# A change to a kernel

A Trainium2 kernel in Tile for eight cores. Each change is traced through the code before it is run; then its result is given, and at the end why.

## The inputs

From the reference program:

~~~python
kernel_name = 'mk_adj_preln_d4_adj_r2_b913ac'
~~~

The reference program's inputs, by name, type and shape, before any split over the cores:

~~~text
x: bfloat16 [2048, 256]
adj: bfloat16 [2048, 2048]
L0_gnn_Wq: bfloat16 [256, 2048]
L0_gnn_Wk: bfloat16 [256, 2048]
L0_gnn_Wv: bfloat16 [256, 2048]
L0_gnn_Wout: bfloat16 [2048, 256]
L1_gnn_W1: bfloat16 [256, 64]
L1_gnn_W2: bfloat16 [64, 64]
L1_gnn_W3: bfloat16 [256, 64]
L1_gnn_U1: bfloat16 [2, 256, 256]
L1_gnn_U2: bfloat16 [2, 256, 256]
L1_gnn_U3: bfloat16 [2, 256, 256]
L1_gnn_gamma: bfloat16 [256]
L1_gnn_beta: bfloat16 [256]
L2_gnn_W: bfloat16 [256, 256]
L2_gnn_b: bfloat16 [256]
L3_gnn_weight: bfloat16 [256, 256]
~~~

## The kernel

This version passes the check below. Parts that the changes do not touch are left out, as marked.

~~~python
from concourse import bass, mybir
from concourse.masks import make_identity
from concourse.replica_groups import PhysicalAddress, get_dma_mask_from_physical, logical_to_physical_core_id
BF = mybir.dt.bfloat16
F32 = mybir.dt.float32
I32 = mybir.dt.int32
A = mybir.AluOpType
ACT = mybir.ActivationFunctionType
AX = mybir.AxisListType
G8 = [list(range(8))]
N_ITERS = 10
LOG2_RANGE = 14.35
DCOLS = 576
SCORE_LIMIT = 60.0
EDGE_LIMIT = 10.0
def input_shard_spec():
    rows = (("core_a", "core_b", "hbm"), None)
    return {"x": rows, "L0_gnn_Wout": rows}
def kernel(tc, ins, outs):
    nc = tc.nc
    out = outs[0]
    V, S, P, T = nc.vector, nc.scalar, nc.gpsimd, nc.tensor
    class Exchange:
        def __init__(self, dsts, sends, stream=None):
            self.ctx = tc.collective(replica_groups=G8, shared_outs=dsts, sems=sends, stream=stream)
            self.cc = self.ctx.__enter__()
            self.left = list(self.cc.sems)
        def send(self, dst, src, **kw):
            sem = self.left.pop(0)
            inc = self.cc.remote_dma_broadcast_einops(dst, src, remote_sem=sem, **(kw or dict(repeat="R p f -> S p R f")))
            self.cc.wait_inc(sem, inc, acquire=[dst])
            if not self.left:
                self.ctx.__exit__(None, None, None)
    def exchange(dst, src, stream=None, **kw):
        Exchange([dst], 1, stream).send(dst, src, **kw)
    with tc.sbuf_pool(name="keep", bufs=1) as keep, tc.sbuf_pool(name="sm", bufs=4) as sm:
        S.preload_act_table_set("natural_log_exp_and_others")
        pid = nc.sync.partition_id()
        x_sb = keep.tile([128, 2, 256], BF, name="x_sb")
        nc.sync.dma_start(out=x_sb[:], in_=ins["x"].rearrange("(t p) f -> p t f", p=128))
        W = {n: keep.tile([128, 2, 2048], BF, name=n) for n in ("Wq", "Wk", "Wv")}
        def load_w(n, pieces=1):
            w = 2048 // pieces
            for c in range(0, 2048, w):
                nc.sync.dma_start(out=W[n][:, :, c:c + w], in_=ins["L0_gnn_" + n][:, c:c + w].rearrange("(k p) f -> p k f", p=128))
        adj_sb = keep.tile([128, 2, 2048], BF, name="adj_sb")
# ... lines 47 to 50 left out
        def small(name, src):
            t_ = keep.tile(list(src.shape), BF, name=name)
            nc.sync.dma_start(out=t_[:], in_=src)
            return t_
# ... lines 55 to 57 left out
        w3d = keep.tile([128, 2, 2, 64], BF, name="w3d")
        for d in range(2):
            nc.sync.dma_start(out=w3d[:, :, d, :], in_=ins["L1_gnn_W3"].rearrange("(k p) f -> p k f", p=128))
        U = []
        for n in ("U1", "U2", "U3"):
            u = keep.tile([128, 2, 2, 256], BF, name=n)
# ... lines 64 to 70 left out
        ident = keep.tile([128, 128], BF, name="ident")
        make_identity(nc, ident[:])
        ones = keep.tile([128, 1], BF, name="ones")
        V.memset(ones[:], 1.0)
        mhalf = keep.tile([128, 2], F32, name="mhalf")
        V.memset(mhalf[:], -0.5)
        eps = keep.tile([128, 1], F32, name="eps")
        V.memset(eps[:], 1e-5)
        gate = keep.tile([128, 128], BF, name="gate")
        V.memset(gate[:], 0.0)
        zero = keep.tile([128, 512], BF, name="zero")
        V.memset(zero[:], 0.0)
        def stats(src):
            st = sm.tile([128, 6], F32, name="st")
            mv = sm.tile([128, 2], F32, name="mv")
            V.bn_stats(out=st[:], in_=src)
            V.bn_aggr(out=mv[:], in_=st[:])
            return mv
        def rstd_of(mv):
            rs = sm.tile([128, 1], F32, name="rs")
            S.activation(rs[:], mv[:, 1:2], ACT.Ln, bias=eps[:])
            S.activation(rs[:], rs[:], ACT.Exp, scale=-0.5)
            return rs
        def scaled_rows(dst, src, mv, rs):
            V.tensor_scalar(out=dst, in0=src, scalar1=mv[:, 0:1], scalar2=rs[:], op0=A.subtract, op1=A.mult)
        def relu_s(out, in_):
            S.activation(out, in_, ACT.Relu)
        def relu_v(out, in_):
            V.tensor_scalar(out=out, in0=in_, scalar1=0.0, scalar2=None, op0=A.max)
        def centre_relu(dst, src, mv):
            V.tensor_scalar(out=dst, in0=src, scalar1=mv[:, 0:1], scalar2=0.0, op0=A.subtract, op1=A.max)
        def transp(ps, src):
            for k in range(2):
                T.transpose(ps[:, k, :], src[:, k * 128:(k + 1) * 128], ident[:])
        psend = keep.tile([128, 2, 8, 256], BF, name="psend")
        precv = keep.tile([128, 2, 8, 256], BF, name="precv")
        adjT = keep.tile([128, 16, 256], BF, name="adjT")
        cs_send = keep.tile([128, 8, 5], F32, name="cs_send")
        cs_recv = keep.tile([128, 8, 5], F32, name="cs_recv")
        deg = keep.tile([128, 2], F32, name="deg")
        w12d = keep.tile([128, 2, 2, 64], BF, name="w12d")
        l2wT = keep.tile([128, 2, 256], BF, name="l2wT")
        with tc.sbuf_pool(name="att", bufs=1) as att, tc.sbuf_pool(name="attw", bufs=3) as attw, \
                tc.psum_pool(name="pst", bufs=2) as pst, tc.psum_pool(name="pacc", bufs=4) as pacc:
            g_own = att.tile([128, 2, 16, 128], BF, name="g_own")
            g_all = att.tile([128, 2, 8, 16, 128], BF, name="g_all")
            qT = att.tile([128, 2, 2048], BF, name="qT")
            kT = att.tile([128, 2, 2048], BF, name="kT")
            vT = att.tile([128, 2, 2048], BF, name="vT")
            vp = att.tile([128, 16, 258], BF, name="vp")
# ... lines 121 to 123 left out
            ps = pst.tile([128, 512], F32, name="warm", tag="st")
            for _ in range(9):
                T.matmul(ps[:], lhsT=gate[:], rhs=zero[:], start=True, stop=True)
            h0 = keep.tile([128, 2, 256], BF, name="h0")
            hT = keep.tile([128, 2, 256], BF, name="hT")
# ... lines 129 to 132 left out
            for t in range(2):
                ps = pacc.tile([128, 2, 128], BF, name="h0ps", tag="acc")
                transp(ps, h0[:, t, :])
                (relu_v if t else relu_s)(hT[:, :, t * 128:(t + 1) * 128], ps[:])
            def project(name, dst, dc, jq, *engs):
                ps = pst.tile([128, 4, 256], F32, name="qkv", tag="st")
                for jj in range(4):
                    j = jq * 4 + jj
                    for kc in range(2):
                        T.matmul(ps[:, jj, :], lhsT=W[name][:, kc, j * 256 + dc * 128: j * 256 + dc * 128 + 128],
                                 rhs=hT[:, kc, :], start=(kc == 0), stop=(kc == 1))
                w = 4 // len(engs)
                for i, eng in enumerate(engs):
                    eng(out=dst[:, dc, :].rearrange("d (i j) -> d j i", j=8)[:, jq * 4 + i * w:jq * 4 + i * w + w, :], in_=ps[:, i * w:i * w + w, :])
            def turn(t, mh):
                ps = pacc.tile([128, 8, 128], BF, name="adjps", tag="acc")
                for m in range(8):
                    mc = mh * 8 + m
                    T.transpose(ps[:, m, :], adj_sb[:, t, mc * 128:(mc + 1) * 128], ident[:])
                V.tensor_copy(out=adjT[:, mh * 8:(mh + 1) * 8, t * 128:(t + 1) * 128], in_=ps[:])
                return ps[:]
            def columns(t, mh):
                return adjT[:, mh * 8:(mh + 1) * 8, t * 128:(t + 1) * 128]
            def exp_edges(src):
                ex = attw.tile([128, 8, 128], BF, name="ex", bufs=2)
                S.activation(ex[:], src, ACT.Exp, scale=2.0)
                return ex
            def edge_mask(t, mh):
                msk = attw.tile([128, 8, 128], BF, name="msk", bufs=2)
                V.tensor_scalar(out=msk[:], in0=columns(t, mh), scalar1=0.0, scalar2=None, op0=A.not_equal)
                return msk
            def send_edges(t, mh, ex, msk):
                gp = g_own[:, t, mh * 8:(mh + 1) * 8, :]
                V.tensor_tensor(out=gp, in0=ex[:], in1=msk[:], op=A.mult)
                exchange(g_all[:, t, :, mh * 8:(mh + 1) * 8, :], gp, repeat="R p m c -> S p R m c")
            def edges(t, mh):
                send_edges(t, mh, exp_edges(columns(t, mh)), edge_mask(t, mh))
# ... lines 170 to 187 left out
            def value_rows(mq):
                ps = pst.tile([128, 4, 256], F32, name="vps", tag="st")
                for mm in range(4):
                    mc = mq * 4 + mm
                    for dc in range(2):
                        T.matmul(ps[:, mm, :], lhsT=vT[:, dc, mc * 128:(mc + 1) * 128], rhs=wout[:, dc, :], start=(dc == 0), stop=(dc == 1))
                (scopy, vcopy)[mq % 2](out=vp[:, mq * 4:mq * 4 + 4, 0:256], in_=ps[:])
            for mq in range(3):
                value_rows(mq)
            w1T = keep.tile([64, 256], BF, name="w1T")
            ps = pacc.tile([64, 2, 128], BF, name="w1ps", tag="acc")
            for k in range(2):
                T.transpose(ps[:, k, :], w1[:, k, :], ident[:])
            V.tensor_copy(out=w1T[:], in_=ps[:].rearrange("p k f -> p (k f)"))
            for t in range(2):
                ps = pacc.tile([128, 2, 128], BF, name="l2ps", tag="acc")
# ... lines 204 to 206 left out
            ps = pacc.tile([128, 2, 64], F32, name="w12ps", tag="acc")
# ... lines 208 to 211 left out
            parts = sm.tile([128, 8], F32, name="parts", bufs=1)
            most = sm.tile([128, 3], BF, name="most", bufs=1)
            cs = sm.tile([128, 16], F32, name="cs", bufs=1)
            deg4 = sm.tile([128, 2, 2], F32, name="deg4", bufs=1)
            def largest(i):
                V.tensor_reduce(out=parts[:, i:i + 1], in_=adj_sb[:, i // 2, i % 2 * 1024:i % 2 * 1024 + 1024], axis=AX.X, op=A.max, apply_absolute_value=True)
            def column_sums(i):
                V.tensor_reduce(out=cs[:, i * 4:i * 4 + 4], in_=adjT[:, i * 4:i * 4 + 4, :], axis=AX.X, op=A.add)
            def row_sums(t):
                for c in range(2):
                    V.tensor_scalar(out=vT[:, 0, 0:1024], in0=adj_sb[:, t, c * 1024:c * 1024 + 1024], scalar1=1.0, scalar2=0.0, op0=A.mult, op1=A.add, accum_out=deg4[:, t, c:c + 1])
            def degrees():
                V.tensor_tensor(out=deg[:], in0=deg4[:, :, 0], in1=deg4[:, :, 1], op=A.add)
            def send_rows(hf):
                exchange(precv[:, hf], psend[:, hf], rearrange="R p S f -> S p R f")
            def send_sums():
                V.tensor_reduce(out=parts[:, 4:5], in_=parts[:, 0:4], axis=AX.X, op=A.max)
                P.tensor_copy(out=cs_send[:, :, 0:2], in_=cs[:].rearrange("p (r t) -> p r t", t=2))
                for r in range(8):
                    P.tensor_copy(out=cs_send[:, r, 2:5], in_=parts[:, 4:7])
                exchange(cs_recv[:], cs_send[:], rearrange="R p S t -> S p R t")
            bound = keep.tile([1, 4], F32, name="bound")
            flag = keep.tile([1, 1], I32, name="flag")
            def square(src, w, i):
                dc, c = i // 2, slice(i % 2 * 1024, i % 2 * 1024 + 1024)
                S.activation(w[:, dc, c], src[:, dc, c], ACT.Square)
            def fold(w, i):
                if i == 0:
                    V.tensor_tensor(out=w[:, 0, :], in0=w[:, 0, :], in1=w[:, 1, :], op=A.add)
                else:
                    for m in (1024, 512):
                        V.tensor_tensor(out=w[:, 0, 0:m], in0=w[:, 0, 0:m], in1=w[:, 0, m:2 * m], op=A.add)
            def score_maxima():
                ps = pst.tile([128, 8], F32, name="nrm", tag="st")
                for i, n in enumerate(("Wq", "Wk")):
                    for c in range(4):
                        T.matmul(ps[:, i * 4 + c:i * 4 + c + 1], lhsT=W[n][:, 0, c * 128:(c + 1) * 128], rhs=ones[:], start=True, stop=True)
                V.tensor_reduce(out=parts[:, 5:7], in_=ps[:].rearrange("p (i c) -> p i c", c=4), axis=AX.X, op=A.max)
            def chip_maxima():
                am = sm.tile([128, 3], F32, name="am1")
                V.tensor_reduce(out=am[:], in_=cs_recv[:, :, 2:5].rearrange("p r i -> p i r"), axis=AX.X, op=A.max)
                V.tensor_copy(out=most[:, 0:2], in_=am[:, 1:3])
                V.tensor_scalar(out=most[:, 2:3], in0=am[:, 0:1], scalar1=EDGE_LIMIT, scalar2=0.0, op0=A.is_le, op1=A.is_equal)
            def score_bound():
                ps = pst.tile([1, 3, 128], BF, name="nrmT", tag="st")
                for i in range(3):
                    T.transpose(ps[:, i, :], most[:, i:i + 1], ident[:])
                V.tensor_reduce(out=bound[:, 0:3], in_=ps[:], axis=AX.X, op=A.max)
            def score_flag():
                V.tensor_tensor(out=bound[:, 3:4], in0=bound[:, 0:1], in1=bound[:, 1:2], op=A.mult)
                V.tensor_scalar(out=bound[:, 3:4], in0=bound[:, 3:4], scalar1=(16.0 * SCORE_LIMIT) ** 2, scalar2=None, op0=A.is_le)
                V.scalar_tensor_tensor(out=bound[:, 3:4], in0=bound[:, 2:3], scalar=0.0, in1=bound[:, 3:4], op0=A.is_equal, op1=A.mult)
                V.tensor_scalar(out=flag[:], in0=bound[:, 3:4], scalar1=0.0, scalar2=None, op0=A.is_equal)
            def normalise(acc, dst, on_act):
                rc = sm.tile([128, 1], F32, name="rc")
                V.tensor_scalar(out=rc[:], in0=acc[:, 256:257], scalar1=1e-30, scalar2=None, op0=A.max)
                V.reciprocal(out=rc[:], in_=rc[:])
                if on_act:
                    S.activation(dst, acc[:, 0:256], ACT.Copy, scale=rc[:])
                else:
                    V.tensor_scalar(out=dst, in0=acc[:, 0:256], scalar1=rc[:], scalar2=None, op0=A.mult)
            def scores(i):
                b, kp = i // 8, i % 8
                hf, r0 = b // 2, (b % 2) * 4
                st = pst.tile([128, 2, 512], F32, name="st", tag="st")
                for kk_ in range(2):
                    kc = kp * 2 + kk_
                    for dc in range(2):
                        T.matmul(st[:, kk_, :], lhsT=kT[:, dc, kc * 128:(kc + 1) * 128],
                                 rhs=qT[:, dc, :].rearrange("d (r h c) -> d h r c", h=2, c=128)[:, hf, r0:r0 + 4, :], start=(dc == 0), stop=(dc == 1))
                es = attw.tile([128, 2, 512], BF, name="es")
                S.activation(es[:], st[:], ACT.Exp, scale=1.0 / 16.0)
                eg = attw.tile([128, 2, 512], BF, name="eg")
                V.tensor_tensor(out=eg[:].rearrange("p k (r c) -> p k r c", r=4), in0=es[:].rearrange("p k (r c) -> p k r c", r=4),
                                in1=g_all[:, hf, r0:r0 + 4, kp * 2:kp * 2 + 2, :].rearrange("p r k c -> p k r c"), op=A.mult)
                return eg
            accs = {}
            raw = att.tile([128, 4, 257], F32, name="raw")
            def finish(b):
                hf, r0 = b // 2, (b % 2) * 4
                rc = sm.tile([128, 4], F32, name="rc4")
                V.tensor_scalar(out=rc[:], in0=raw[:, :, 256], scalar1=1e-30, scalar2=None, op0=A.max)
                V.reciprocal(out=rc[:], in_=rc[:])
                for q in range(4):
                    P.tensor_scalar(out=psend[:, hf, r0 + q, :], in0=raw[:, q, 0:256], scalar1=rc[:, q:q + 1], scalar2=None, op0=A.mult)
            def values(i, eg):
                b, kp = i // 8, i % 8
                hf, r0 = b // 2, (b % 2) * 4
                if kp == 0:
                    for q in range(4):
                        accs[q] = pacc.tile([128, 257], F32, name="acc", tag="acc")
                if kp < 7:
                    order = [(kk_, q) for kk_ in range(2) for q in range(4)]
                else:
                    order = [(kk_, q) for q in range(4) for kk_ in range(2)]
                for kk_, q in order:
                    kc = kp * 2 + kk_
                    T.matmul(accs[q][:], lhsT=eg[:, kk_, q * 128:(q + 1) * 128], rhs=vp[:, kc, 0:257], start=(kc == 0), stop=(kc == 15))
                    if kc == 15 and b == 3:
                        normalise(accs[q], psend[:, hf, r0 + q, :], q < 3)
                    elif kc == 15:
                        (S.copy if q % 2 else V.tensor_copy)(out=raw[:, q, :], in_=accs[q][:])
            def exact(r, hf):
# ... lines 315 to 320 left out
                mx = sm.tile([128, 2], F32, name="mx")
                for c in range(2):
                    st = pst.tile([128, 1024], F32, name="sx", tag="st")
# ... lines 324 to 334 left out
                nm = sm.tile([128, 1], F32, name="nm")
                V.tensor_reduce(out=nm[:], in_=mx[:], axis=AX.X, op=A.max, negate=True)
                for c in range(2):
                    S.activation(prob[:, c * 1024:(c + 1) * 1024], sts[c][:], ACT.Exp, bias=nm[:])
                V.tensor_tensor(out=prob, in0=prob, in1=msk, op=A.mult)
                acc = pacc.tile([128, 257], F32, name="xacc", tag="acc")
                for c in range(2):
                    ps = pst.tile([128, 8, 128], BF, name="xps", tag="st")
                    for k in range(8):
                        T.transpose(ps[:, k, :], prob[:, (c * 8 + k) * 128:(c * 8 + k + 1) * 128], ident[:])
                    V.tensor_copy(out=probT[:, c * 1024:(c + 1) * 1024], in_=ps[:].rearrange("p k q -> p (k q)"))
                for kc in range(16):
                    T.matmul(acc[:], lhsT=probT[:, kc * 128:(kc + 1) * 128], rhs=vp[:, kc, 0:257], start=(kc == 0), stop=(kc == 15))
                normalise(acc, psend[:, hf, bass.ds(r, 1), :].rearrange("p o f -> p (o f)"), False)
            rsr, csr, dis2, dis3 = (keep.tile([128, 2], F32, name=n) for n in ("rsr", "csr", "dis2", "dis3"))
            scalars = []
            def node_scalars():
                rsum = sm.tile([128, 2], F32, name="rsum")
                V.tensor_scalar(out=rsum[:], in0=deg[:], scalar1=1.0, scalar2=None, op0=A.add)
                V.tensor_scalar(out=rsr[:], in0=rsum[:], scalar1=1e-12, scalar2=None, op0=A.max)
                V.reciprocal(out=rsr[:], in_=rsr[:])
                V.tensor_reduce(out=csr[:], in_=cs_recv[:, :, 0:2].rearrange("p r t -> p t r"), axis=AX.X, op=A.add)
                V.tensor_scalar(out=csr[:], in0=csr[:], scalar1=1.0, scalar2=1e-12, op0=A.add, op1=A.max)
                V.reciprocal(out=csr[:], in_=csr[:])
                V.tensor_scalar(out=dis2[:], in0=deg[:], scalar1=1e-8, scalar2=None, op0=A.add)
                P.tensor_tensor(out=dis2[:], in0=dis2[:], in1=mhalf[:], op=A.pow)
                z3 = sm.tile([128, 2], F32, name="z3")
                V.tensor_scalar(out=z3[:], in0=rsum[:], scalar1=0.0, scalar2=None, op0=A.is_equal)
                V.tensor_tensor(out=dis3[:], in0=rsum[:], in1=z3[:], op=A.add)
                P.tensor_tensor(out=dis3[:], in0=dis3[:], in1=mhalf[:], op=A.pow)
                V.tensor_scalar(out=z3[:], in0=z3[:], scalar1=-1.0, scalar2=1.0, op0=A.mult, op1=A.add)
                scalars.append(z3)
            def node_scalars_end():
                V.tensor_tensor(out=dis3[:], in0=dis3[:], in1=scalars.pop()[:], op=A.mult)
            side = {}
            def during(i, f, *args):
                side.setdefault(i, []).append((f, args))
            for i in range(2):
                during(i, edges, 1, i)
            for i in range(4):
                during(2 + i, square, qT, W["Wq"], i)
                during(9 + i, square, kT, W["Wk"], i)
                during(2 + i, largest, i)
                during(9 + i, column_sums, i)
            for i in range(2):
                during(6 + i, fold, W["Wq"], i)
                during(13 + i, fold, W["Wk"], i)
            during(15, score_maxima)
            during(17, send_sums)
            during(19, row_sums, 0)
            during(20, row_sums, 1)
            during(21, degrees)
            during(23, node_scalars)
            during(25, chip_maxima)
            during(26, score_bound)
            during(28, score_flag)
            during(29, node_scalars_end)
            during(18, send_rows, 0)
            for b in range(3):
                during(8 * b + 8, finish, b)
            egs = {0: scores(0), 1: scores(1)}
            for i in range(32):
                values(i, egs.pop(i))
                if i + 2 < 32:
                    egs[i + 2] = scores(i + 2)
                for f, args in side.get(i, ()):
                    f(*args)
            ps = pst.tile([128, 512], F32, name="warm", tag="st")
            for _ in range(5):
                T.matmul(ps[:], lhsT=gate[:], rhs=zero[:], start=True, stop=True)
            manual.__exit__(None, None, None)
            unsafe = nc.values_load(flag[0:1, 0:1], min_val=0, max_val=1)
            with tc.If(unsafe > 0):
                with tc.For_i(0, 8, 1) as r:
                    for hf in range(2):
                        exact(r, hf)
# ... lines 411 to 413 left out
        with tc.sbuf_pool(name="l1", bufs=1) as l1, tc.psum_pool(name="pb", bufs=4) as pb:
            x1 = l1.tile([128, 2, 256], F32, name="x1")
            x1b = l1.tile([128, 2, 256], F32, name="x1b")
            h1 = l1.tile([128, 2, 256], BF, name="h1")
            Zacc = l1.tile([128, 2, 256], F32, name="Zacc")
            TT = l1.tile([128, 2, 256], BF, name="TT")
            ys = l1.tile([128, 2, 512], BF, name="ys")
            recv1 = l1.tile([128, 2, 8, 512], BF, name="recv1")
            kk = [l1.tile([128, 128], BF, name="kk%d" % i) for i in range(2)]
            rk = [l1.tile([128, 8, 128], BF, name="rk%d" % i) for i in range(2)]
            rx = [l1.tile([128, 2, 8, 258], BF, name="rx%d" % i) for i in range(2)]
            for r_ in rx:
                P.memset(r_[:, :, :, 256:258], 1.0)
            q = [l1.tile([128, 256], BF, name="q%d" % i) for i in range(2)]
            def warm(count):
                ps = pb.tile([128, 512], F32, name="warm", tag="b")
                for _ in range(count):
                    T.matmul(ps[:], lhsT=gate[:], rhs=zero[:], start=True, stop=True)
            def transposed(src, name, copy):
                ps = pb.tile([128, 2, 128], BF, name="tps", tag="b")
                transp(ps, src)
                dst = l1.tile([128, 2, 128], BF, name=name, tag=name, bufs=2)
                copy(dst[:], ps[:])
                return dst
            def kq(ex, srcT, t, step):
                ps = pb.tile([128, 2, 128], F32, name="kqps", tag="b")
                for i, w in ((1, w3d), (0, w12d)):
                    for kc in range(2):
                        T.matmul(ps[:, i, :], lhsT=w[:, kc].rearrange("p d f -> p (d f)"), rhs=srcT[:, kc, :], start=(kc == 0), stop=(kc == 1))
                half = slice(t * 64, t * 64 + 64)
                V.tensor_copy(out=kk[step][half, :], in_=ps[half, 1, :])
                ex.send(rk[step][half], kk[step][half])
                S.copy(out=q[step][:, t * 128:(t + 1) * 128], in_=ps[:, 0, :])
            class Nucleus:
                def __init__(self, step):
                    self.step = step
                    self.e = [l1.tile([128, 2048], BF, name="e%d" % n, tag="e%d" % n) for n in range(2)]
                    self.jv = l1.tile([128, 2048], BF, name="jv", tag="jv")
                    self.ja = l1.tile([128, 2048 - DCOLS], BF, name="ja", tag="ja")
                    self.em = [l1.tile([128, 2048], BF, name="em%d" % n, tag="em%d" % n) for n in range(2)]
                    self.at = [l1.tile([128, 16, 128], BF, name="at%d" % n, tag="at%d" % n) for n in range(2)]
                    self.xo, self.lg, self.mx, self.zz = {}, {}, {}, {}
                    self.tt, self.thr, self.st = [None, None], [None, None], {}
                def logits(self, n, t):
                    lg = self.lg[n, t] = pb.tile([128, 1024], F32, name="ps", tag="b")
                    for rh in range(2):
                        T.matmul(lg[:, rh * 512:(rh + 1) * 512], lhsT=q[self.step][t * 64:(t + 1) * 64, n * 128:(n + 1) * 128],
                                 rhs=rk[self.step][t * 64:(t + 1) * 64, rh * 4:(rh + 1) * 4, :], start=True, stop=True)
                def largest(self, n, t):
                    if n not in self.mx:
                        self.mx[n] = sm.tile([128, 2], F32, name="mx")
                    V.tensor_reduce(out=self.mx[n][:, t:t + 1], in_=self.lg[n, t][:], axis=AX.X, op=A.max)
                def exponents(self, n):
                    nm = sm.tile([128, 1], F32, name="nm")
                    V.tensor_reduce(out=nm[:], in_=self.mx[n][:], axis=AX.X, op=A.max, negate=True)
                    self.zz[n] = sm.tile([128, 3], F32, name="zz")
                    for i, (c0, c1) in enumerate(((0, DCOLS), (DCOLS, 1024), (1024, 2048))):
                        S.activation(self.e[n][:, c0:c1], self.lg[n, c0 // 1024][:, c0 % 1024:(c1 - 1) % 1024 + 1], ACT.Exp, bias=nm[:], accum_out=self.zz[n][:, i:i + 1])
                def begin(self, n):
                    zz = self.zz[n]
                    z, zr = (sm.tile([128, 1], F32, name=nm_) for nm_ in ("z", "zr"))
                    V.tensor_tensor(out=zr[:], in0=zz[:, 1:2], in1=zz[:, 2:3], op=A.add)
                    V.tensor_tensor(out=z[:], in0=zr[:], in1=zz[:, 0:1], op=A.add)
                    self.tt[n] = sm.tile([128, 1], F32, name="tt")
                    V.tensor_scalar(out=self.tt[n][:], in0=z[:], scalar1=0.0999 / 2048.0 * 2.0 ** (LOG2_RANGE / 2), scalar2=None, op0=A.mult)
                    self.thr[n] = sm.tile([128, 1], F32, name="thr")
                    V.scalar_tensor_tensor(out=self.thr[n][:], in0=z[:], scalar=0.9, in1=zr[:], op0=A.mult, op1=A.subtract)
                def launch(self, n, k):
                    t, e, ja = self.tt[n], self.e[n], self.ja
                    f, cn, h, d, td = (sm.tile([128, 1], F32, name=nm_) for nm_ in ("f", "cn", "h", "d", "td"))
                    S.activation(ja[:], e[:, DCOLS:2048], ACT.Relu, bias=t[:], scale=-1.0, accum_out=h[:])
                    V.tensor_scalar(out=self.jv[:, DCOLS:2048], in0=e[:, DCOLS:2048], scalar1=t[:], scalar2=0.0, op0=A.is_le, op1=A.add, accum_out=cn[:])
                    V.scalar_tensor_tensor(out=self.jv[:, 0:DCOLS], in0=e[:, 0:DCOLS], scalar=t[:], in1=e[:, 0:DCOLS], op0=A.is_gt, op1=A.mult, accum_out=f[:])
                    up = 2.0 ** (LOG2_RANGE / 2 ** (k + 1)) if k < N_ITERS else 1.0
                    dn = 1.0 / up if k < N_ITERS else 2.0 ** (-LOG2_RANGE / 2 ** k)
                    P.tensor_scalar(out=d[:], in0=t[:], scalar1=up - dn, scalar2=None, op0=A.mult)
                    P.tensor_scalar(out=td[:], in0=t[:], scalar1=dn, scalar2=None, op0=A.mult)
                    self.st[n] = (f, cn, h, d, td)
                def update(self, n):
                    f, cn, h, d, td = self.st[n]
                    m, c1 = (sm.tile([128, 1], F32, name=nm_) for nm_ in ("m", "c1"))
                    P.tensor_scalar(out=c1[:], in0=cn[:], scalar1=self.tt[n][:], scalar2=self.thr[n][:], op0=A.mult, op1=A.add)
                    P.tensor_scalar(out=m[:], in0=f[:], scalar1=h[:], scalar2=c1[:], op0=A.add, op1=A.is_ge)
                    self.tt[n] = sm.tile([128, 1], F32, name="tt")
                    P.tensor_scalar(out=self.tt[n][:], in0=m[:], scalar1=d[:], scalar2=td[:], op0=A.mult, op1=A.add)
# ... lines 499 to 511 left out
                def mask(self, n):
                    halves = [slice(c, c + 1024) for c in (0, 1024)]
                    for c in halves:
                        V.tensor_scalar(out=self.jv[:, c], in0=self.e[n][:, c], scalar1=self.tt[n][:], scalar2=None, op0=A.is_gt)
                    for c in halves:
                        V.tensor_tensor(out=self.em[n][:, c], in0=self.e[n][:, c], in1=self.jv[:, c], op=A.mult)
                def turn(self, n, hh):
                    ps = pb.tile([128, 8, 128], BF, name="ps", tag="b")
                    for c in range(8):
                        T.transpose(ps[:, c, :], self.em[n][:, (hh * 8 + c) * 128:(hh * 8 + c + 1) * 128], ident[:])
                    at = self.at[n]
                    for c in (0, 4):
                        (V.tensor_copy if n == 1 and hh == 1 else S.copy)(out=at[:, hh * 8 + c:hh * 8 + c + 4, :], in_=ps[:, c:c + 4, :])
                def product(self, n, t):
                    if t == 0:
                        self.xo[n] = pb.tile([128, 258], F32, name="xo", tag="b")
                    for r in range(8):
                        T.matmul(self.xo[n][:, 0:257], lhsT=self.at[n][:, t * 8 + r, :], rhs=rx[self.step][:, t, r, 0:257],
                                 start=(t == 0 and r == 0), stop=(t == 1 and r == 7))
                def mass(self, n):
                    mass = sm.tile([128, 1], F32, name="mass")
                    V.reciprocal(out=mass[:], in_=self.xo[n][:, 256:257])
                    return self.xo[n][:, 0:256], mass
            def spmm(rcv, own, w, manual=False):
                pss = [pb.tile([128, w], F32, name="spmm", tag="b") for _ in range(2)]
                for t in range(2):
                    for n in range(2):
                        if t == 0 and own is not None:
                            T.matmul(pss[n][:], lhsT=ident[:], rhs=own(n), start=True, stop=False)
                        for r in range(8):
                            T.matmul(pss[n][:], lhsT=adjT[:, r * 2 + t, n * 128:(n + 1) * 128], rhs=rcv(t, r),
                                     start=(own is None and t == 0 and r == 0), stop=(t == 1 and r == 7))
                return pss
            with tc.manual_schedule(engines=everything):
                ex = Exchange([rk[0][:]], 2, "k")
                warm(5)
                xps = []
                for t in range(2):
                    ps = pb.tile([128, 256], F32, name="x1ps", tag="b")
                    T.matmul(ps[:], lhsT=ident[:], rhs=x_sb[:, t, :], start=True, stop=False)
                    for r in range(8):
                        T.matmul(ps[:], lhsT=ident[:], rhs=precv[:, t, r, :], start=False, stop=(r == 7))
                    xps.append(ps)
                warm(4)
                mvs = [stats(xps[t][:]) for t in range(2)]
                rss = [rstd_of(mv) for mv in mvs]
# ... lines 558 to 560 left out
                for t in range(2):
                    h1T.append(transposed(h1[:, t, :], "hT0", relu_s))
                for t in range(2):
                    kq(ex, h1T[t], t, 0)
# ... lines 565 to 577 left out
            def s_times_h1():
                sums[0] = spmm(lambda t, r: rx[0][:, t, r, 0:256], lambda n: h1[:, n, :], 256)
            def h1_rows():
                for n in range(2):
                    S.copy(out=TT[:, n, :], in_=sums[0][n][:])
            def h1_turn():
                for n in range(2):
                    TTt[n] = transposed(TT[:, n, :], "TTt", V.tensor_copy)
            def h1_weights(n):
                for ui, sc in ((0, rsr), (1, csr)):
                    ps = pb.tile([128, 512], F32, name="ps", tag="b")
                    for kc in range(2):
                        T.matmul(ps[:], lhsT=TTt[n][:, kc, :], rhs=U[ui][:, kc].rearrange("p s f -> p (s f)"), start=(kc == 0), stop=(kc == 1))
                    TTt[n, ui] = ps
            def h1_scaled(n, ui):
                ps, sc = TTt[n, ui], (rsr, csr)[ui]
                S.activation(ys[:, n, ui * 256:(ui + 1) * 256], ps[:, 256:512], ACT.Copy, scale=sc[:, n:n + 1])
                prev = h1 if ui == 0 else Zacc
                V.scalar_tensor_tensor(out=Zacc[:, n, :], in0=ps[:, 0:256], scalar=sc[:, n:n + 1], in1=prev[:, n, :], op0=A.mult, op1=A.add)
            def h1_send(n):
                exs[0].send(recv1[:, n], ys[:, n, :])
# ... lines 599 to 601 left out
            def s_times_ys():
                sums[1] = spmm(lambda t, r: recv1[:, t, r, :], lambda n: ys[:, n, :], 512)
            def ys_rows(n, ui):
                sc = (rsr, csr)[ui]
                V.scalar_tensor_tensor(out=Zacc[:, n, :], in0=sums[1][n][:, ui * 256:(ui + 1) * 256], scalar=sc[:, n:n + 1], in1=Zacc[:, n, :], op0=A.mult, op1=A.add)
# ... lines 607 to 610 left out
            xa1 = l1.tile([128, 2, 256], BF, name="xa1")
            xu = l1.tile([128, 2, 256], BF, name="xu")
            with tc.manual_schedule(engines=everything):
# ... lines 614 to 617 left out
                def scaled(n):
                    xo, mass = step0.mass(n)
                    V.tensor_scalar(out=xa1[:, n, :], in0=xo, scalar1=mass[:], scalar2=None, op0=A.mult)
                def rows_turned(n):
                    if n == 0:
                        small["t"] = pb.tile([128, 2, 4, 256], BF, name="small", tag="b")
                        small["f"] = pb.tile([128, 2, 512], F32, name="fold", tag="b")
                    tps = small["t"][:, n, 0, :].rearrange("p (k c) -> p k c", k=2)
                    transp(tps, xa1[:, n, :])
                    xT = l1.tile([128, 2, 128], BF, name="xT", tag="xT", bufs=2)
                    S.copy(out=xT[:], in_=tps)
                    return xT
                def keys(n, xT):
                    kps = small["t"][:, n, 2:4, :].bitcast(F32)
                    for i, w in ((1, w3d), (0, w12d)):
                        for kc in range(2):
                            T.matmul(kps[:, i, :], lhsT=w[:, kc].rearrange("p d f -> p (d f)"), rhs=xT[:, kc, :], start=(kc == 0), stop=(kc == 1))
                    half = slice(n * 64, n * 64 + 64)
                    S.copy(out=kk[1][half, :], in_=kps[half, 1, :])
                    ex.send(rk[1][half], kk[1][half])
                    return kps
                def queries(n, kps):
                    (V.tensor_copy if n else S.copy)(out=q[1][:, n * 128:(n + 1) * 128], in_=kps[:, 0, :])
                def fold_u3(n, xT):
                    ps = small["f"][:, n, :]
                    for kc in range(2):
                        T.matmul(ps, lhsT=xT[:, kc, :], rhs=U[2][:, kc].rearrange("p s f -> p (s f)"), start=(kc == 0), stop=(kc == 1))
                    S.copy(out=xu[:, n, :], in_=ps[:, 256:512])
# ... lines 646 to 683 left out
                for n in range(2):
                    P.tensor_tensor(out=x1b[:, n, :], in0=x1[:, n, :], in1=bet[:], op=A.add)
            Y = l1.tile([128, 2, 256], F32, name="Y")
            x2 = l1.tile([128, 2, 256], F32, name="x2")
            x2b = l1.tile([128, 2, 256], F32, name="x2b")
            x3 = l1.tile([128, 2, 256], F32, name="x3")
            x4 = l1.tile([128, 2, 256], BF, name="x4")
            snd = {i: l1.tile([128, 2, 256], BF, name="snd%d" % i) for i in (2, 3)}
            rcv = {i: l1.tile([128, 2, 8, 256], BF, name="rcv%d" % i) for i in (2, 3)}
            og = l1.tile([128, 2, 8, 256], BF, name="og")
            V.memset(og[:], 0.0)
            def centred(src, dis, n):
                mv = stats(src)
                rs = rstd_of(mv)
                P.tensor_tensor(out=rs[:], in0=rs[:], in1=dis[:, n:n + 1], op=A.mult)
                c = l1.tile([128, 256], BF, name="c", tag="c", bufs=2)
                centre_relu(c[:], src, mv)
                return c, rs
            def conv(ex, i, n, c, rs, wT):
                cT = transposed(c, "cT", S.copy)
                ps = pb.tile([128, 256], F32, name="ps", tag="b")
                for kc in range(2):
                    T.matmul(ps[:], lhsT=cT[:, kc, :], rhs=wT[:, kc, :], start=(kc == 0), stop=(kc == 1))
                S.activation(snd[i][:, n, :], ps[:], ACT.Copy, scale=rs[:])
                ex.send(rcv[i][:, n], snd[i][:, n, :])
            with tc.manual_schedule(engines=everything):
# ... lines 710 to 713 left out
                def bn(key, src):
                    stat[key] = sm.tile([128, 6], F32, name="st")
                    V.bn_stats(out=stat[key][:], in_=src)
                def moments(key):
                    mv = sm.tile([128, 2], F32, name="mv")
                    V.bn_aggr(out=mv[:], in_=stat[key][:])
                    stat[key] = mv
                    return rstd_of(mv)
                def y_rows(n):
                    xo, mass = step1.mass(n)
                    V.scalar_tensor_tensor(out=Y[:, n, :], in0=xo, scalar=mass[:], in1=Zacc[:, n, :], op0=A.mult, op1=A.add)
                def y_moments(n):
                    norm[n] = moments(("y", n))
                def y_scaled(n):
                    V.scalar_tensor_tensor(out=Y[:, n, :], in0=Y[:, n, :], scalar=stat["y", n][:, 0:1], in1=gam[:], op0=A.subtract, op1=A.mult)
                def x2_rows(n):
                    V.scalar_tensor_tensor(out=x2[:, n, :], in0=Y[:, n, :], scalar=norm[n][:], in1=x1b[:, n, :], op0=A.mult, op1=A.add)
                def x2_moments(n):
                    rs = moments(("x", n))
                    P.tensor_tensor(out=rs[:], in0=rs[:], in1=dis2[:, n:n + 1], op=A.mult)
                    return rs
                def x2_centred(n):
                    c = l1.tile([128, 256], BF, name="c", tag="c", bufs=2)
                    centre_relu(c[:], x2[:, n, :], stat["x", n])
                    return c
# ... lines 739 to 770 left out
                for n in range(2):
                    P.tensor_tensor(out=x2b[:, n, :], in0=x2[:, n, :], in1=l2b[:], op=A.add)
                warm(3)
                pss = spmm(lambda t, r: rcv[2][:, t, r, :], None, 256)
                ex = Exchange([rcv[3][:]], 2, "x")
                for n in range(2):
                    V.scalar_tensor_tensor(out=x3[:, n, :], in0=pss[n][:], scalar=dis2[:, n:n + 1], in1=x2b[:, n, :], op0=A.mult, op1=A.add)
                    warm(2)
                    conv(ex, 3, n, *centred(x3[:, n, :], dis3, n), l3w)
                warm(5)
                pss = spmm(lambda t, r: rcv[3][:, t, r, :], lambda n: snd[3][:, n, :], 256)
                for n in range(2):
                    tmp = l1.tile([128, 256], F32, name="tmp3", tag="tmp3", bufs=2)
                    S.activation(tmp[:], pss[n][:], ACT.Relu, scale=dis3[:, n:n + 1])
                    V.tensor_tensor(out=x4[:, n, :], in0=tmp[:], in1=x3[:, n, :], op=A.add)
            pieces = [(n, slice(c, c + 64)) for n in range(2) for c in (0, 64)]
            with tc.collective(replica_groups=G8, shared_outs=[og[:]], sems=4, stream="k") as cc:
                for arm in tc.SwitchCoreId([mybir.EngineType.Pool]):
                    rank = arm.logical % 8
                    chip = [logical_to_physical_core_id(arm.logical - rank + r, arm.node_id_4, trn_type="TRN2") for r in range(8)]
                    target = PhysicalAddress.from_phys(chip[0], node_id=arm.node_id_4)
                    masks = [get_dma_mask_from_physical(c, chip[0]) for c in chip]
                    for i, (n, half) in enumerate(pieces):
                        cc.remote_dma(og[half, n, rank, :], x4[half, n, :], remote_sem=cc.sems[i], pid=target.pnc, routing_id=target.rid,
                                      dma_engine_mask=masks[rank])
                    if rank == 0:
                        for i, (n, half) in enumerate(pieces):
                            cc.wait_inc(cc.sems[i], sum(bin(m).count("1") for m in masks), acquire=[og[half, n]])
            for n, half in pieces:
                nc.sync.dma_start(out=out.rearrange("(r t p) f -> t p r f", r=8, t=2)[n, half], in_=og[half, n])
~~~

## The check

Each version is built for the chip and then run in the instruction-level simulator with its race detector on. The run must end, and the outputs must be finite and agree with the reference within bounds. A version can fail by a data race, a semaphore race, a deadlock, NaN or inf, wrong values, a read of memory that it has not written, or a refusal by the build. The simulator fills memory that was never written with NaN and refuses most reads of bytes that still belong to an earlier tile. Tile gives a tile its slot at its first write; tiles of one tag take their slots in the order in which the code first writes them, while other ready work may be reordered; a deadlock over slots is found when the kernel is built. The race detector takes semaphore waits and drains, with what follows from them, as order. Queue order serves between TensorE's matmuls and transposes, except in the row-tile case below; on another engine it does not order a compute instruction's write after an earlier compute instruction's read, whatever the distance. It also counts as data races, when nothing orders them, two engines on one PSUM bank and 32-partition quadrant, reads included; two matmuls from different row tiles of one tiling mode into one bank and quadrant; and two Pool instructions in which different Q7 cores both read or both write the same 16 partitions, the cores being counted from each operand's start partition. A wait on an engine's compute instruction covers its earlier compute instructions. Most reads of SBUF or PSUM bytes last written under another tensor's name are refused, padding included.

## Change 1, to the kernel above

~~~diff
--- before.py
+++ after.py
@@ -108,6 +108,7 @@
         cs_send = keep.tile([128, 8, 5], F32, name="cs_send")
         cs_recv = keep.tile([128, 8, 5], F32, name="cs_recv")
         deg = keep.tile([128, 2], F32, name="deg")
+        og = keep.tile([128, 2, 8, 256], BF, name="og")
         w12d = keep.tile([128, 2, 2, 64], BF, name="w12d")
         l2wT = keep.tile([128, 2, 256], BF, name="l2wT")
         with tc.sbuf_pool(name="att", bufs=1) as att, tc.sbuf_pool(name="attw", bufs=3) as attw, \
@@ -210,7 +211,8 @@
             for d in range(2):
                 V.tensor_copy(out=w12d[:, :, d, :], in_=ps[:])
             parts = sm.tile([128, 8], F32, name="parts", bufs=1)
-            most = sm.tile([128, 3], BF, name="most", bufs=1)
+            most = sm.tile([128, 3], F32, name="most", bufs=1)
+            most_row = sm.tile([1, 384], F32, name="most_row", bufs=1)
             cs = sm.tile([128, 16], F32, name="cs", bufs=1)
             deg4 = sm.tile([128, 2, 2], F32, name="deg4", bufs=1)
             def largest(i):
@@ -252,16 +254,14 @@
                 V.tensor_reduce(out=am[:], in_=cs_recv[:, :, 2:5].rearrange("p r i -> p i r"), axis=AX.X, op=A.max)
                 V.tensor_copy(out=most[:, 0:2], in_=am[:, 1:3])
                 V.tensor_scalar(out=most[:, 2:3], in0=am[:, 0:1], scalar1=EDGE_LIMIT, scalar2=0.0, op0=A.is_le, op1=A.is_equal)
+                nc.sync.dma_start(out=most_row[:], in_=most[:])
             def score_bound():
-                ps = pst.tile([1, 3, 128], BF, name="nrmT", tag="st")
-                for i in range(3):
-                    T.transpose(ps[:, i, :], most[:, i:i + 1], ident[:])
-                V.tensor_reduce(out=bound[:, 0:3], in_=ps[:], axis=AX.X, op=A.max)
-            def score_flag():
-                V.tensor_tensor(out=bound[:, 3:4], in0=bound[:, 0:1], in1=bound[:, 1:2], op=A.mult)
-                V.tensor_scalar(out=bound[:, 3:4], in0=bound[:, 3:4], scalar1=(16.0 * SCORE_LIMIT) ** 2, scalar2=None, op0=A.is_le)
-                V.scalar_tensor_tensor(out=bound[:, 3:4], in0=bound[:, 2:3], scalar=0.0, in1=bound[:, 3:4], op0=A.is_equal, op1=A.mult)
-                V.tensor_scalar(out=flag[:], in0=bound[:, 3:4], scalar1=0.0, scalar2=None, op0=A.is_equal)
+                V.tensor_reduce(out=bound[:, 0:3], in_=most_row[:].rearrange("o (p i) -> o i p", i=3), axis=AX.X, op=A.max)
+                P.tensor_tensor(out=bound[:, 3:4], in0=bound[:, 0:1], in1=bound[:, 1:2], op=A.mult)
+                P.tensor_scalar(out=bound[:, 3:4], in0=bound[:, 3:4], scalar1=(16.0 * SCORE_LIMIT) ** 2, scalar2=None, op0=A.is_le)
+                P.tensor_scalar(out=bound[:, 2:3], in0=bound[:, 2:3], scalar1=0.0, scalar2=None, op0=A.is_equal)
+                P.tensor_tensor(out=bound[:, 3:4], in0=bound[:, 2:3], in1=bound[:, 3:4], op=A.mult)
+                P.tensor_scalar(out=flag[:], in0=bound[:, 3:4], scalar1=0.0, scalar2=None, op0=A.is_equal)
             def normalise(acc, dst, on_act):
                 rc = sm.tile([128, 1], F32, name="rc")
                 V.tensor_scalar(out=rc[:], in0=acc[:, 256:257], scalar1=1e-30, scalar2=None, op0=A.max)
@@ -348,24 +348,22 @@
                 normalise(acc, psend[:, hf, bass.ds(r, 1), :].rearrange("p o f -> p (o f)"), False)
             rsr, csr, dis2, dis3 = (keep.tile([128, 2], F32, name=n) for n in ("rsr", "csr", "dis2", "dis3"))
             scalars = []
-            def node_scalars():
-                rsum = sm.tile([128, 2], F32, name="rsum")
-                V.tensor_scalar(out=rsum[:], in0=deg[:], scalar1=1.0, scalar2=None, op0=A.add)
-                V.tensor_scalar(out=rsr[:], in0=rsum[:], scalar1=1e-12, scalar2=None, op0=A.max)
-                V.reciprocal(out=rsr[:], in_=rsr[:])
+            rsum, z3 = (sm.tile([128, 2], F32, name=n, bufs=1) for n in ("rsum", "z3"))
+            def node_sums():
+                P.tensor_scalar(out=rsum[:], in0=deg[:], scalar1=1.0, scalar2=None, op0=A.add)
+                P.tensor_scalar(out=rsr[:], in0=rsum[:], scalar1=1e-12, scalar2=None, op0=A.max)
                 V.tensor_reduce(out=csr[:], in_=cs_recv[:, :, 0:2].rearrange("p r t -> p t r"), axis=AX.X, op=A.add)
                 V.tensor_scalar(out=csr[:], in0=csr[:], scalar1=1.0, scalar2=1e-12, op0=A.add, op1=A.max)
+                P.tensor_scalar(out=dis2[:], in0=deg[:], scalar1=1e-8, scalar2=None, op0=A.add)
+                P.tensor_tensor(out=dis2[:], in0=dis2[:], in1=mhalf[:], op=A.pow)
+                P.tensor_scalar(out=z3[:], in0=rsum[:], scalar1=0.0, scalar2=None, op0=A.is_equal)
+                P.tensor_tensor(out=dis3[:], in0=rsum[:], in1=z3[:], op=A.add)
+                P.tensor_tensor(out=dis3[:], in0=dis3[:], in1=mhalf[:], op=A.pow)
+                P.tensor_scalar(out=z3[:], in0=z3[:], scalar1=-1.0, scalar2=1.0, op0=A.mult, op1=A.add)
+                P.tensor_tensor(out=dis3[:], in0=dis3[:], in1=z3[:], op=A.mult)
+            def node_scalars():
+                V.reciprocal(out=rsr[:], in_=rsr[:])
                 V.reciprocal(out=csr[:], in_=csr[:])
-                V.tensor_scalar(out=dis2[:], in0=deg[:], scalar1=1e-8, scalar2=None, op0=A.add)
-                P.tensor_tensor(out=dis2[:], in0=dis2[:], in1=mhalf[:], op=A.pow)
-                z3 = sm.tile([128, 2], F32, name="z3")
-                V.tensor_scalar(out=z3[:], in0=rsum[:], scalar1=0.0, scalar2=None, op0=A.is_equal)
-                V.tensor_tensor(out=dis3[:], in0=rsum[:], in1=z3[:], op=A.add)
-                P.tensor_tensor(out=dis3[:], in0=dis3[:], in1=mhalf[:], op=A.pow)
-                V.tensor_scalar(out=z3[:], in0=z3[:], scalar1=-1.0, scalar2=1.0, op0=A.mult, op1=A.add)
-                scalars.append(z3)
-            def node_scalars_end():
-                V.tensor_tensor(out=dis3[:], in0=dis3[:], in1=scalars.pop()[:], op=A.mult)
             side = {}
             def during(i, f, *args):
                 side.setdefault(i, []).append((f, args))
@@ -373,25 +371,24 @@
                 during(i, edges, 1, i)
             for i in range(4):
                 during(2 + i, square, qT, W["Wq"], i)
-                during(9 + i, square, kT, W["Wk"], i)
+                during(8 + i, square, kT, W["Wk"], i)
                 during(2 + i, largest, i)
-                during(9 + i, column_sums, i)
+                during((10, 11, 16, 17)[i], column_sums, i)
             for i in range(2):
-                during(6 + i, fold, W["Wq"], i)
-                during(13 + i, fold, W["Wk"], i)
-            during(15, score_maxima)
-            during(17, send_sums)
-            during(19, row_sums, 0)
-            during(20, row_sums, 1)
-            during(21, degrees)
-            during(23, node_scalars)
-            during(25, chip_maxima)
-            during(26, score_bound)
-            during(28, score_flag)
-            during(29, node_scalars_end)
-            during(18, send_rows, 0)
+                during(8 + i, fold, W["Wq"], i)
+                during(12 + i, fold, W["Wk"], i)
+                during(20 + i, row_sums, i)
+            during(18, score_maxima)
+            during(19, send_sums)
+            during(19, send_rows, 0)
+            during(24, degrees)
+            during(24, node_sums)
+            during(25, node_scalars)
+            during(22, chip_maxima)
+            during(25, score_bound)
             for b in range(3):
                 during(8 * b + 8, finish, b)
+            during(3, P.memset, og[:], 0.0)
             egs = {0: scores(0), 1: scores(1)}
             for i in range(32):
                 values(i, egs.pop(i))
@@ -544,9 +541,9 @@
                 return pss
             with tc.manual_schedule(engines=everything):
                 ex = Exchange([rk[0][:]], 2, "k")
-                warm(5)
                 xps = []
                 for t in range(2):
+                    warm(5 - 3 * t)
                     ps = pb.tile([128, 256], F32, name="x1ps", tag="b")
                     T.matmul(ps[:], lhsT=ident[:], rhs=x_sb[:, t, :], start=True, stop=False)
                     for r in range(8):
@@ -690,8 +687,6 @@
             x4 = l1.tile([128, 2, 256], BF, name="x4")
             snd = {i: l1.tile([128, 2, 256], BF, name="snd%d" % i) for i in (2, 3)}
             rcv = {i: l1.tile([128, 2, 8, 256], BF, name="rcv%d" % i) for i in (2, 3)}
-            og = l1.tile([128, 2, 8, 256], BF, name="og")
-            V.memset(og[:], 0.0)
             def centred(src, dis, n):
                 mv = stats(src)
                 rs = rstd_of(mv)
~~~

### Trace

1. Hunks in order.
   - `og`, [128,2,8,256] BF, moves from pool `l1` to pool `keep`.
   - `most` becomes F32, and a new `most_row` [1,384] F32 enters `sm` with `bufs=1`.
   - `chip_maxima` gains a DMA from `most` to `most_row`.
   - `score_bound` drops its PSUM tile `nrmT` (tag `st`) and three transposes, and absorbs `score_flag` on Pool.
   - `node_scalars` splits into `node_sums` (mostly Pool) and two reciprocals; `rsum` and `z3` get one buffer each.
   - The `during` table is retimed, and `P.memset` of `og` runs at trip 3.
   - `warm(5)` becomes `warm(5 - 3 * t)` inside the loop over `t`.
   - The old `og` tile and its Vector memset go.

2. `og` and space. Does 8192 B per partition fit in `keep` while the attention pools are open? `keep` spans the kernel, and `att` and `attw` are nested in it. `l1` opens only after they close, so the old place did not add to this phase. A total is needed, in bytes per partition, small tiles padded to 32.

3. `keep`, printed tiles only.
   - `x_sb` 1024, three `W` 24576, `adj_sb` 8192, `w3d` 512, three `U` 6144: 40448.
   - `ident` 256, `gate` 256, `zero` 1024, and `ones`, `mhalf`, `eps` 96: 42080.
   - `psend`, `precv`, `adjT` at 8192 each: 66656.
   - `cs_send` and `cs_recv` 320, `deg` 32, `w12d` 512, `l2wT` 1024: 68544.
   - `h0` and `hT` 2048, `w1T` 512, `bound` and `flag` 64, four node scalars 128: 71296.
   - With `og` the sum is 79488.

4. `att`: `g_own` 8192; `g_all` 2·8·16·128·2 = 65536; `qT`, `kT`, `vT` 24576; `vp` 16·258·2 = 8256; `raw` 4·257·4 = 4112, padded to 4128. That makes 110688. `attw`: `ex` and `msk` two slots of 2048 each, 8192; `es` and `eg` three slots of 2048 each, 12288. That makes 20480. Together they take 131168.

5. `sm`: tags with four slots of 32 B are `st`, `mv`, `rs`, `am1`, `rc`, `rc4`, `mx`, `nm`, `zz`, `z`, `zr`, `tt`, `thr`, `f`, `cn`, `h`, `d`, `td`, `m`, `c1`, `mass`. These are 21 tags at 128, so 2688. `parts`, `most`, `deg4` take 96 and `cs` 64. `rsum` and `z3`, now one slot each, take 64. `most_row` takes 384·4 = 1536 on every partition, although it uses one. The sum is 4448.

6. Total of printed tiles after the change: 79488 + 131168 + 4448 = 215104. The Trainium skill's SBUF page gives 224 KiB active per partition less 16 KiB of descriptor scratch, about 208 KiB or 212992 B. The printed tiles alone are 2112 B over. Could padding explain the excess? Without it the small tiles save about 2.4 KiB, leaving a few hundred bytes under the limit.

7. The left-out tiles settle that remainder. `wout` is read as `wout[:, dc, :]` with 256 output columns over two `dc`, so it takes 1024 B. `w1[:, k, :]` takes 256 B, and `l3w` as used in `conv` another 1024 B. `gam`, `bet` and `l2b` are read as 256-wide rows. The declarations are left out (lines 47 to 70 in part), yet all are live names. `wout` is read in the attention phase itself, and the loads sit with `keep`. Even unpadded, the sum passes 212992.

8. Does the same count admit the version before? Remove `og` 8192 and `most_row` 1536, and give `rsum` and `z3` four slots each (+192): 215104 − 9728 + 192 = 205568. That leaves about 7 KiB for the left-out tiles, which likely come to about 5 KiB. It fits, narrowly, so the count does not contradict the passing constant. `row_sums` using `vT` for scrap and `square` reusing `W` fit a nearly full memory.

9. Could `og` share bytes with something dead? `keep` has `bufs=1` and each name its own tag, so no slot is shared. `og` is written at trip 3 while `g_all`, `qT`, `kT` and `adjT` are live, and read at the end; its lifetime covers the peak.

10. `most_row` order. `most` is [128,3], read partition by partition, so element p·3+i lands at that offset. `o (p i) -> o i p` with i=3 restores it. The 384 elements agree in number; whether a copy with differing shapes is accepted is not shown, and the Trainium skill does not say. Bytes are fully written before `V.tensor_reduce`, and Tile's tracked dependency orders the DMA before it.

11. `score_bound` on Pool: operands are `bound` and `flag`, SBUF, start partition 0, so one Q7 core touches them. The `is_equal` of column 2 then the product gives the same flag as the old `scalar_tensor_tensor`. Pool touches no PSUM here.

12. Retiming. `square` of `kT` runs at trips 8 to 11 and `fold` at 12 and 13; `Wq` squares at 2 to 5 and folds at 8 and 9. `score_maxima` at 18 follows both. `column_sums` at 10, 11, 16, 17 and `largest` at 2 to 5 precede `send_sums` at 19. `finish(0)` and `finish(1)` at 8 and 16 precede `send_rows` at 19. `chip_maxima` at 22 follows the exchange; `score_bound` at 25 follows it. `row_sums` at 20 and 21 precede `degrees` at 24, which is appended before `node_sums`. The order holds.

13. `node_sums`: `rsum`, `rsr`, `dis2`, `z3`, `dis3` on Pool all start at partition 0. `z3` is overwritten after `dis3` reads it, a dependency Tile records. The values match the old ones, and `node_scalars` at 25 inverts `rsr` and `csr` once.

14. The `warm` change: t=0 gives 5 matmuls, t=1 gives 2, in tag `b` with four slots. First writes run warm, x1ps, warm, x1ps; the two x1ps tiles are held past `stats`, and the next `warm(4)` waits on nothing but TensorE work. No slot cycle follows.

15. Weighing: order, values and slots trace cleanly. The shape of the new DMA is an open point. The ranking fault is space: moving `og` into `keep` raises the attention peak by 8 KiB, with 1.5 KiB more for `most_row`, past the usable partition, and the build meets it before any run. The forecast is a refusal for lack of SBUF; the doubt lies in the left-out declarations and the exact usable size.

Verdict before the run: the build refuses it (chance of passing: 27 in 100).

### Result

The version was refused by the build.

~~~text
ValueError: Not enough space for pool "attw" with 20 kb per partition, max_allocated=0 in MemoryType.SB. There was 12.90625 kb per partition left
Pool allocated at kernel.py:114
~~~

## Trying a fix

Step 6 holds: `attw` asks for 20 KiB and finds 12.90625, so 7.09375 KiB (7264 B) are missing, and `og` in `keep` holds 8192 B there. Returning `og` to `l1` frees enough; its zeroing stays on Pool, beside the `rx` memsets, well before the final collective.

~~~diff
--- before.py
+++ after.py
@@ -109,5 +109,4 @@
         cs_recv = keep.tile([128, 8, 5], F32, name="cs_recv")
         deg = keep.tile([128, 2], F32, name="deg")
-        og = keep.tile([128, 2, 8, 256], BF, name="og")
         w12d = keep.tile([128, 2, 2, 64], BF, name="w12d")
         l2wT = keep.tile([128, 2, 256], BF, name="l2wT")
@@ -389,5 +388,4 @@
             for b in range(3):
                 during(8 * b + 8, finish, b)
-            during(3, P.memset, og[:], 0.0)
             egs = {0: scores(0), 1: scores(1)}
             for i in range(32):
@@ -422,4 +420,6 @@
             for r_ in rx:
                 P.memset(r_[:, :, :, 256:258], 1.0)
+            og = l1.tile([128, 2, 8, 256], BF, name="og")
+            P.memset(og[:], 0.0)
             q = [l1.tile([128, 256], BF, name="q%d" % i) for i in range(2)]
             def warm(count):
~~~

Room for `attw` becomes 20.90625 KiB against 20, so 928 B stay free. `l1` held `og` before the change, though `sm` is now 1344 B larger under it. The memset follows the last uses of the attention bytes, as the `rx` memsets do. The chief doubt is a fault the refusal hid: the DMA from [128, 3] to [1, 384] may be rejected for its shapes, or the retimed trips may meet a race. Chance of passing: 72 in 100.

The patched version passed the check.

The pass confirms that returning `og` to `l1` makes room for `attw`, that `l1` still fits above the larger `sm`, and that the copy from `most` to `most_row` is accepted; the patched version was not run on a chip. The patch cures the shortage. It gives up the zeroing at trip 3. `most_row` still takes 1536 bytes in `sm` after its only use; `att` could hold it. No hunk was tested alone.

## Why change 1 failed

The deciding rule is that a pool opened inside another adds to it, so SBUF must hold all the pools that are open at the same time. The `with` lines show the nesting, and the build applied the rule at `attw`. Before the change `og` stood in `l1`, which opens only after `att` and `attw` have closed. `most_row` adds to the same peak, but returning its 1536 bytes alone would not have been enough.

On a chip. The build refuses this version, so no program exists and nothing reaches a chip.

The trace in hindsight. Step 6 decided it, step 7 supplied the remainder, and step 8 checked the count against the earlier kernel.

The recount agrees with step 6. Dropping the padding saves 2474 bytes, which would have left a few hundred free, and `wout` at 1024 passes that.

Steps 7 and 8 rested on left-out declarations. If 212992 is the usable size, the shortage of 7264 bytes less the 2112 of step 6 gives 5152 bytes of unprinted tiles, close to the "about 5 KiB" of step 8. The tiles named in step 7 come to 3840 if all are BF. The message gives only what was left, so it does not settle the usable size by itself.

The patched version keeps the DMA from `most` to `most_row`, and its pass closes the open point of step 10 for the check.

To carry over. When a change adds a buffer to a pool that stays open longer, or moves one there, add up the bytes per partition at the phase where the open pools take the most. If the sum does not fit, allocate the buffer in a pool that is open only in the phase that needs it, or free other bytes at the peak.
